# A change to a kernel

A Trainium2 kernel in raw Bass. Each change is traced through the code before it is run; then its result is given, and at the end why.

## The inputs

From the reference program:

~~~python
kernel_name = 'mk_audio_tower_d2_tok_audfeat512_r4_019aff'
~~~

The reference program's inputs, by name, type and shape:

~~~text
x: float32 [32, 500, 64]
L0_tok_weight: float32 [128, 192]
L0_tok_bias: float32 [1, 128]
L0_attn_theta_log: float32 [256]
L0_attn_nu_log: float32 [256]
L0_attn_gamma_log: float32 [256]
L0_attn_B_re: float32 [256, 128]
L0_attn_B_im: float32 [256, 128]
L0_attn_C_re: float32 [128, 256]
L0_attn_C_im: float32 [128, 256]
L0_attn_D: float32 [128, 128]
L0_ffn_gate_weight: float32 [16, 128]
L0_ffn_w1: float32 [16, 512, 128]
L0_ffn_w2: float32 [16, 128, 512]
L1_attn_Wq: float32 [128, 128]
L1_attn_Wk: float32 [128, 128]
L1_attn_Wv: float32 [128, 128]
L1_attn_Wo: float32 [128, 128]
L1_attn_idx_sample: int32 [38]
L1_ffn_w1: float32 [64, 128, 256]
L1_ffn_b1: float32 [64, 256]
L1_ffn_w2: float32 [64, 256, 128]
L1_ffn_b2: float32 [64, 128]
L1_ffn_router_w: float32 [128, 64]
L1_ffn_router_b: float32 [64]
~~~

## The kernel

This version passes the check below. Parts that the changes do not touch are left out, as marked.

~~~python
from contextlib import ExitStack
import concourse.bass as bass
from concourse import mybir
ALU = mybir.AluOpType
ACT = mybir.ActivationFunctionType
X = mybir.AxisListType.X
F32 = mybir.dt.float32
F16 = mybir.dt.float16
BF16 = mybir.dt.bfloat16
I32 = mybir.dt.int32
U32 = mybir.dt.uint32
B, L, D = 32, 166, 128
T = B * L
HALF = L // 2
NT = 2 * B
CH = 2 * L
NC = T // CH
# ... lines 18 to 21 left out
E0, FF0 = 16, 512
FC = FF0 // 128
E1, FF1, TOP1 = 64, 256, 42
HC = FF1 // 128
# ... lines 26 to 29 left out
GE, NG = 16, 4
TW, CW = 128, 384
NTW, NCW = 42, 14
TP = NTW * TW
WB = 896
NWB = TP // WB
LIFT = 16.0
ST = 384
NST = (2 * T + E0 * (ST - 1)) // ST
SHARE = 1.0 / 64
# ... lines 40 to 58 left out
    return nc.values_load_multi_w_load_instructions(cells, engines=[eng.engine], min_val=low, max_val=high)[1]
# ... lines 60 to 62 left out
    for _ in range(WARM):
        nc.tensor.matmul(k.bank[:, 7, :], k.sel[:, 0, :], k.sel[:, 0:4, :].rearrange("p a b -> p (a b)"), start=True, stop=True)
STEP = 4
LC = -(-L // STEP)
GB = 8
GC = GB * LC
NGR = B // GB
GTOK = GB * L
GT = -(-GTOK // TW)
KEPT = 3
PASSES = tuple((m, min(m + 3, GT)) for m in range(0, GT, 3))
TIMES = LC + STEP - 1
TABLE_ANGLE = 60
class RecurrenceTables:
    def __init__(self, nc, k, ctx):
        def sb(name, shape, dt=F32):
            return ctx.enter_context(nc.sbuf_tensor(f"lru_{name}", shape, dt))
# ... lines 80 to 94 left out
        self.w_out = sb("w_out", [128, STEP + 1, 2, 2, 128])
        self.b_turned = sb("b_turned", [128, 2, 3, 128])
        self.on_diag = sb("on_diag", [128, 2, 2, STEP, 128])
        self.w_in = sb("w_in", [128, 2, 2, STEP, 128])
# ... lines 99 to 110 left out
        self.done = k.semaphore("lru_tables_ready")
# ... lines 112 to 124 left out
    def pool_diagonals(self, pool, ident):
        pool.wait_ge(self.factors_made, 1)
        shape = [128, 2 * STEP, 128]
# ... lines 128 to 139 left out
    def act_turned_inputs(self, act):
        act.wait_ge(self.gammas, 1)
        act.wait_ge(self.b_product, 1)
        for p in range(2):
            turned = self.k.bank[:, 7, 2 * p * 128:(2 * p + 2) * 128]
            self.nc.scalar.activation(self.b_turned[:, p, 0:2].rearrange("p q d -> p (q d)"), turned, ACT.Copy,
                                      scale=self.par[:, 2, p:p + 1]).then_inc(self.done, 1)
# ... lines 147 to 151 left out
    def dve_tables(self, dve, made, count):
# ... lines 153 to 160 left out
        def exponential(out, x, cols):
# ... lines 162 to 168 left out
            src, dst = w[4], w[5]
            for c in (1.0 / 720, 1.0 / 120, 1.0 / 24, 1.0 / 6, 0.5, 1.0):
                step(v.scalar_tensor_tensor(dst, src, c, w[3], ALU.add, ALU.mult))
                src, dst = dst, src
# ... lines 173 to 216 left out
    def dve_out_tables(self, dve):
        v, work, w_out, w_cr, factor = self.nc.vector, self.work, self.w_out, self.w_cr, self.factor
# ... lines 219 to 232 left out
def constants_and_tokens(nc, k, x, w_tok, bias, tables):
    with ExitStack() as ctx:
        xs = ctx.enter_context(nc.sbuf_tensor("xs", [KT, 2, T], F32))
# ... lines 236 to 239 left out
        w_in = k.semaphore("tok_w_in")
# ... lines 241 to 244 left out
        made = k.semaphore("const_made")
        MADE = 8
        block = ctx.enter_context(nc.Block())
        @block.sync
        def _(sp):
            tables.sync_parameters(sp)
            sp.dma_start(wt[:], w_tok).then_inc(w_in, 16)
            sp.dma_start(bs[:], bias).then_inc(w_in, 16)
            for p in range(parts):
                cols = slice(p * per * CH, (p + 1) * per * CH)
                sp.dma_start(xs[:, :, cols], x[:, :, cols]).then_inc(x_in[p], 16)
                if p == 1:
                    tables.sync_weights(sp)
        @block.gpsimd
        def _(pool):
# ... lines 260 to 284 left out
        def _(pe):
            pe.wait_ge(w_in, 32)
            for p in range(parts):
                pe.wait_ge(x_in[p], 16)
                for cc in range(per):
                    c = p * per + cc
                    if c >= 4:
                        pe.wait_ge(h_ready, c - 3)
                    for q in range(2):
                        last = nc.tensor.matmul(k.bank[:, c % 4, 0:CH], wt[:, q, :], xs[:, q, c * CH:(c + 1) * CH],
                                                start=(q == 0), stop=(q == 1))
                    last.then_inc(prod, 1)
                if p == parts - 2:
                    pe.wait_ge(made, MADE)
                    tables.pe_turn_inputs(pe)
        @block.vector
        def _(dve):
            tables.dve_tables(dve, made, MADE)
        @block.scalar
        def _(act):
            act.wait_ge(w_in, 32)
            for c in range(NC):
                act.wait_ge(prod, c + 1)
                nc.scalar.activation(k.h[:, c * CH:(c + 1) * CH], k.bank[:, c % 4, 0:CH], ACT.Identity,
                                     bias=bs[:]).then_inc(h_ready, 1)
                if c == NC // 2:
                    tables.act_sines(act)
            tables.act_turned_inputs(act)
DEEP, AHEAD = 4, 3
class Statistics:
    def __init__(self, nc, k, ctx, name, width, tile, count, first, sq=None):
        self.nc, self.k = nc, k
        self.width, self.tile, self.count, self.first = width, tile, count, first
        self.per = width // tile
        self.tiles = count * self.per
        if sq is None:
            sq = ctx.enter_context(nc.sbuf_tensor(f"{name}_sq", [128, DEEP, width], F32))
        self.sq = sq
        self.st = ctx.enter_context(nc.sbuf_tensor(f"{name}_st", [tile, 4, self.tiles], F32))
        self.mean = k.semaphore(f"{name}_mean")
        self.centred = k.semaphore(f"{name}_centred")
        self.squared = k.semaphore(f"{name}_squared")
        self.var = k.semaphore(f"{name}_variance")
        self.root = k.semaphore(f"{name}_root")
        self.step = k.semaphore(f"{name}_step")
        self.ready = k.semaphore(f"{name}_rstd_ready")
# ... lines 331 to 419 left out
def norm_statistics(nc, k, name, table):
    with ExitStack() as ctx:
        stats = Statistics(nc, k, ctx, name, CH, HALF, NC, NC // 2)
        block = ctx.enter_context(nc.Block())
        @block.tensor
        def _(pe):
            stats.pe_most(pe)
            stats.pe_last(pe)
        @block.vector
        def _(dve):
            stats.dve_most(dve)
            stats.dve_begin(dve, 1)
            stats.dve_end(dve, 1)
        @block.scalar
        def _(act):
            stats.act_most(act, table)
            stats.act_root(act, 1)
# ... lines 437 to 440 left out
class Routing:
    def __init__(self, nc, k, ctx):
        def sb(name, shape, dt=F32):
            return ctx.enter_context(nc.sbuf_tensor(f"ro_{name}", shape, dt))
        self.nc, self.k = nc, k
        self.owner_i = sb("owner_i", [1, NST], I32)
        self.row_i = sb("row_i", [1, NST], I32)
        self.fill_i = sb("fill_i", [1, E0], I32)
        self.owned = sb("owned", [NST, 2, E0])
        self.sent = [k.semaphore(f"ro_rows_sent{p}") for p in range(2)]
        self.filled = k.semaphore("ro_ends_filled")
        self.rt = k.hc[0:E0, :]
    def begin(self, ctx, on_diag, work, va, room):
        nc, k = self.nc, self.k
        def sb(name, shape, dt=F32):
            return ctx.enter_context(nc.sbuf_tensor(f"ro_{name}", shape, dt))
        def sem(name):
            return k.semaphore(f"ro_{name}")
# ... lines 459 to 466 left out
        self.raw = room[:, cut:cut + 2 * GT * (128 + E0)].bitcast(F32).rearrange("p (n d) -> p n d", n=GT)
# ... lines 468 to 472 left out
        self.scale = sb("scale", [128, GT])
# ... lines 474 to 500 left out
        self.made = sem("made")
# ... lines 502 to 511 left out
        self.first = sem("rows_first")
# ... lines 513 to 520 left out
        self.kept = sem("weights_kept")
# ... lines 522 to 532 left out
    def token_bank(self, r, b):
        bank = (4 * r + b) % 2 if r < NGR - 1 else 2 + b
        m, end = PASSES[b]
# ... lines 536 to 576 left out
    def pe_products(self, pe, r, b, y_added, u_ready):
# ... lines 578 to 589 left out
        first, end = PASSES[b]
# ... lines 591 to 600 left out
    def pe_turn(self, pe, n):
# ... lines 602 to 605 left out
        first, end = PASSES[b]
# ... lines 607 to 614 left out
    def act_raw(self, act, r):
        sc = self.nc.scalar
        def keep(b):
            n = len(PASSES) * r + b
            first, end = PASSES[b]
# ... lines 620 to 623 left out
        def squares(b):
# ... lines 625 to 648 left out
    def act_keep(self, act, n):
        k, (r, b) = self.k, divmod(n, len(PASSES))
        first, end = PASSES[b]
# ... lines 652 to 672 left out
    def dve_choose(self, dve, r):
        v = self.nc.vector
        shape = [128, GT, E0]
# ... lines 676 to 686 left out
        v.scalar_tensor_tensor(self.mask[:].rearrange("p e n -> p n e"), self.left[:, :, 0:E0], CUT,
                               self.valid[:].unsqueeze(2).broadcast_to(shape), ALU.is_le, ALU.mult).then_inc(self.counted, 1)
# ... lines 689 to 697 left out
    def dve_place(self, dve, r):
        v, width = self.nc.vector, E0 * GT
        shape = [128, E0, GT]
# ... lines 701 to 722 left out
    def dve_tables(self, dve):
        v = self.nc.vector
        count, whole, ends, start, coef, share = (self.few[:, q] for q in range(6))
        rows, used = self.owner[:, 1], self.owner[:, 2]
        wide = [128, NST, E0 - 1]
# ... lines 728 to 746 left out
        self.link(dve, v.tensor_scalar(count, count, 1.0, None, ALU.max))
# ... lines 748 to 750 left out
        self.link(dve, v.reciprocal(share, count))
        v.tensor_tensor(self.owned[:, 0], self.owned[:, 0], share[0:NST], ALU.mult).then_inc(self.owned_made, 1)
BIG = float(1 << 20)
def recurrence(nc, k, tables, routing):
    a = k.a
    with ExitStack() as ctx:
        def sb(name, shape, dt=F32):
            return ctx.enter_context(nc.sbuf_tensor(f"lru_{name}", shape, dt))
        def sem(name):
            return k.semaphore(f"lru_{name}")
        w_out, w_in, lags, decay, b_turned, on_diag = (tables.w_out, tables.w_in, tables.lags, tables.decay, tables.b_turned,
                                                       tables.on_diag)
        PERG = NC // NGR
        UB = NGR
        diag = sb("diag", [128, 2, 4, HALF])
        ut = sb("ut", [128, UB, STEP, GC])
# ... lines 767 to 769 left out
        xc = sb("xc", [128, 2, GC])
        xsn = sb("xs", [128, 2, GC])
        state_of = sb("state", [128, 2, 2, 2, GB, LC + 1])
        piece = E0 * FF0 // NC
        room = k.weights[:, 1].rearrange("p a b -> p (a b)")
# ... lines 775 to 781 stand in the diff
        blank = sem("blank")
        in_product = sem("in_tables_product")
        lag_product = sem("lag_tables_product")
# ... lines 785 to 792 left out
        y_ready = sem("y_ready")
        y_added = sem("y_added")
        raw_in = [sem(f"w0_in{p}") for p in range(2)]
        w_high, w_wide = (sem(f"w0_{n}") for n in ("high", "wide"))
        block = ctx.enter_context(nc.Block())
        w0_first, w0_second = mixture.w0_parts
        @block.sync
        def _(sp):
            routing.sync_start(sp)
            for p in range(NC):
# ... lines 803 to 810 stand in the diff
            def diagonal(c):
                if c >= 2:
                    pool.wait_ge(spread, c - 1)
                g.tensor_tensor(diag[:, c % 2], k.ident[:, 0:HALF].unsqueeze(1).broadcast_to([128, 4, HALF]),
                                k.rstd[:, 4 * c:4 * c + 4].unsqueeze(2).broadcast_to([128, 4, HALF]),
                                ALU.mult).then_inc(diag_ready, 1)
            for c in range(2):
                diagonal(c)
            for c in range(2, NC):
                diagonal(c)
                if c == PERG + 1:
                    routing.pool_start(pool)
            for r in range(NGR):
                routing.pool_send(pool, r)
            mixture.pool_clear(pool)
        @block.scalar
        def _(act):
            sc = nc.scalar
            for p in range(2):
                act.wait_ge(in_product, p + 1)
                sc.activation(w_in[:, p].rearrange("p q m d -> p q (m d)"), k.bank[:, 2 + 2 * p:4 + 2 * p, :], ACT.Copy).then_inc(in_ready, 1)
            def widen(n):
                j, cols = n % 2, slice(n * piece, (n + 1) * piece)
                act.wait_ge(raw_in[j], 16 * (n // 2 + 1))
                sc.activation(w0_first[:, cols], wst[:, j, :], ACT.Copy).then_inc(w_high, 1)
                if n >= 2:
                    act.wait_ge(k.w0_split, n - 1)
                sc.activation(wide[:, j], wst[:, j, :], ACT.Copy, scale=1.0 / SHARE).then_inc(w_wide, 1)
            act.wait_ge(lag_product, 1)
            sc.activation(lags[:].rearrange("p j d -> p (j d)"), k.bank[:, 6, :], ACT.Copy).then_inc(lag_ready, 1)
# ... lines 841 to 853 left out
        def _(dve):
# ... lines 855 to 870 left out
            def state_part(g, p):
# ... lines 872 to 889 left out
                v.tensor_tensor(by_step(xc[:]), by_step(gs[:]), tab(cos, p), ALU.mult).then_inc(back, 1)
                v.tensor_tensor(by_step(xsn[:]), by_step(gs[:]), tab(sin, p), ALU.mult).then_inc(back, 1)
                dve.wait_ge(back, 2 * m + 2)
                if g >= 2:
                    dve.wait_ge(y_ready, STEP * (g - 1))
                for q, op in enumerate((ALU.subtract, ALU.add)):
                    v.tensor_tensor(state_of[:, g % 2, p, q, :, 1:], xc[:, q].rearrange("p (b s) -> p b s", b=GB),
                                    xsn[:, 1 - q].rearrange("p (b s) -> p b s", b=GB), op).then_inc(state, 1)
            def add(g, i):
                n = STEP * g + i
                steps = LC if i < L % STEP else LC - 1
                dve.wait_ge(y_ready, n + 1)
# ... lines 902 to 904 left out
            def split(n):
                cols = slice(n * piece, (n + 1) * piece)
                dve.wait_ge(w_high, n + 1)
                dve.wait_ge(w_wide, n + 1)
                v.scalar_tensor_tensor(w0_second[:, cols], w0_first[:, cols], 1.0 - 1.0 / SHARE, wide[:, n % 2], ALU.mult,
                                       ALU.add).then_inc(k.w0_split, 1)
            v.memset(ut[:], 0.0).then_inc(blank, 1)
            v.memset(state_of[:, :, :, :, :, 0:1], 0.0).then_inc(blank, 1)
# ... lines 913 to 953 left out
        def _(pe):
# ... lines 955 to 986 left out
            def output(g, i):
# ... lines 988 to 999 left out
                last.then_inc(y_ready, 1)
# ... lines 1001 to 1037 left out
            mixture.pe(pe)
class Normed:
    def __init__(self, nc, k, ctx, name, width=CH, tile=HALF):
        self.nc, self.k = nc, k
        self.width, self.tile, self.tiles = width, tile, width // tile
        self.diag = ctx.enter_context(nc.sbuf_tensor(f"{name}_diag", [128, 2, self.tiles, tile], F32))
        self.ut = ctx.enter_context(nc.sbuf_tensor(f"{name}_ut", [128, 2, width], F32))
        self.diag_ready = k.semaphore(f"{name}_diag_ready")
        self.spread = k.semaphore(f"{name}_rstd_spread")
        self.u_ready = k.semaphore(f"{name}_u_ready")
    def pool_diagonal(self, pool, c, j, stats):
        k, shape = self.k, [128, self.tiles, self.tile]
        pool.wait_ge(stats.ready, stats.part_of(c) + 1)
        pool.wait_ge(self.spread, c + 1)
        self.nc.gpsimd.tensor_tensor(
            self.diag[:, j], k.ident[:, 0:self.tile].unsqueeze(1).broadcast_to(shape),
            k.rstd[:, bass.ts(c, self.tiles)].unsqueeze(2).broadcast_to(shape), ALU.mult).then_inc(self.diag_ready, 1)
# ... lines 1055 to 1060 left out
    def dve_apply(self, dve, c, j):
        dve.wait_ge(self.spread, c + 3)
        self.nc.vector.tensor_tensor(self.ut[:, j, :], self.k.hc[:, bass.ts(c, self.width)], self.k.bank[:, j, 0:self.width],
                                     ALU.mult).then_inc(self.u_ready, 1)
# ... lines 1065 to 1071 stand in the diff
    def dve_sets(self, n):
        return n - n // self.BY_ACT
    def wait_summed(self, eng, n):
        if self.act_sums(n):
# ... lines 1076 to 1082 stand in the diff
        states = state_of.rearrange("p a b c d e -> p (a b c d e)")
        self.hsum = states[:, 0:FC * E0 * E0].rearrange("p (f x) -> p f x", f=FC)
# ... lines 1085 to 1091 stand in the diff
        self.silu = sem("silu_ready")
        self.summed = sem("silu_summed")
        self.parts_turned = sem("tile_sums_turned")
        self.parts_kept = sem("tile_sums_kept")
        self.by_expert = sem("expert_sums")
        self.gathered = sem("expert_gathered")
        self.y_ready = sem("y_ready")
        self.y_kept = sem("y_kept")
        self.out = sem("out_ready")
# ... lines 1101 to 1108 stand in the diff
        return self.span(c).stop - self.span(c).start
    def set_banks(self, j):
# ... lines 1111 to 1122 stand in the diff
            rows += load_rows(self.nc, sp, routing.row_i[0:1, first:min(first + 16, NST)], 0, SPARE)
        sp.wait_ge(routing.filled, 16 * (E0 + 1))
        for q, groups in enumerate((1, NGR - 1)):
            sp.wait_ge(routing.sent[q], 16 * 2 * groups * GT)
        for j in range(NST):
# ... lines 1128 to 1135 stand in the diff
        g.memset(self.ym[:], 0.0).then_inc(self.cleared, 1)
    def act(self, act):
        load_table(self.nc, self.k, 1, ACT.Silu)
# ... lines 1139 to 1148 left out
    def dve(self, dve):
# ... lines 1150 to 1159 left out
        v.tensor_copy(self.hsum[:, :, 0:E0 * E0:E0 + 1], k.bank[:, 1, 0:FC * E0].rearrange("p (f e) -> p f e", f=FC)).then_inc(self.gathered, 1)
        dve.wait_ge(self.y_ready, 1)
# ... lines 1162 to 1165 left out
    def pe(self, pe):
        t, k, routing = self.nc.tensor, self.k, self.routing
        FP, PARTS, SETS, RING = self.FP, self.PARTS, self.SETS, self.RING
        pe.wait_ge(k.w0_split, NC)
        pe.wait_ge(routing.slots, NGR)
        pe.wait_ge(routing.kept, NGR * len(PASSES))
        pe.wait_ge(routing.owners, 1)
        for j in range(NST):
# ... lines 1174 to 1176 left out
            pe.wait_ge(self.x_in[j % RING], 16 * (j // RING + 1))
            for f in range(FC):
# ... lines 1179 to 1181 left out
                for m in range(2):
                    last = t.matmul(self.set_banks(n)[:, f % FP], self.w0_parts[m][:, bass.ds(expert * FF0 + f * 128, 128)],
                                    self.xt[:, j % RING, m], start=(m == 0), stop=(m == 1))
                if f % FP == FP - 1:
                    last.then_inc(self.up, 1)
        pe.wait_ge(k.w2_in, 16 * 4)
        pe.wait_ge(self.silu, PARTS * NST)
        pe.wait_ge(self.summed, self.dve_sets(PARTS * NST))
        for f in range(FC):
# ... lines 1191 to 1194 left out
        for f in range(FC):
            last = t.matmul(k.bank[:, 1, f * E0:(f + 1) * E0], self.part_t[:, f * 128:(f + 1) * 128], routing.owned[:, 0], start=True, stop=True)
        last.then_inc(self.by_expert, 1)
# ... lines 1198 to 1204 stand in the diff
        for c in range(NCW):
            if c >= 4:
                pe.wait_ge(self.added, c - 3)
            t.matmul(k.bank[:, c % 4, 0:self.size(c)], self.ym[:], k.hc[:, self.span(c)], start=True, stop=True).then_inc(self.out, 1)
class Choice:
    def __init__(self, nc, k, ctx):
        def sb(name, shape, dt=F32):
            return ctx.enter_context(nc.sbuf_tensor(f"ch_{name}", shape, dt))
        self.nc, self.k = nc, k
        self.cand = sb("cand", [128, L + 8])
        self.best = sb("best", [128, 8])
        self.chosen = sb("chosen", [128, L])
        self.count = sb("count", [128, L])
        self.rank = sb("rank", [128, 2, L], BF16)
        self.rank_t = sb("rank_t", [HALF, 2, 2 * 128])
        self.measures = k.semaphore("ch_measures_turned")
        self.step = k.semaphore("ch_step")
        self.counted = k.semaphore("ch_counted")
        self.turned = k.semaphore("ch_counts_turned")
        self.kept = k.semaphore("ch_counts_kept")
        self.n = 0
# ... lines 1226 to 1229 left out
    def pe_measures(self, pe, g, m_all, cols):
# ... lines 1231 to 1246 left out
    def dve_number(self, dve, g):
# ... lines 1248 to 1253 left out
        v.tensor_tensor(self.count[:], self.count[:], self.chosen[:], ALU.mult).then_inc(self.counted, 1)
        dve.wait_ge(self.counted, g + 1)
        v.tensor_copy(self.rank[:, g], self.count[:]).then_inc(self.kept, 1)
# ... lines 1257 to 1262 left out
    def dve_keep(self, dve, g, cols):
        dve.wait_ge(self.turned, g + 1)
        self.nc.vector.tensor_copy(self.rank_t[:, :, g * 128:(g + 1) * 128],
                                   self.k.bank[0:HALF, 6, cols:cols + 256].rearrange("p (a b) -> p a b", a=2)).then_inc(self.kept, 1)
def sparse_attention(nc, k, spent):
    a = k.a
    with ExitStack() as ctx:
        def sb(name, shape, dt=F32):
            return ctx.enter_context(nc.sbuf_tensor(f"at_{name}", shape, dt))
        def sem(name):
            return k.semaphore(f"at_{name}")
        GR = HG * NU
        q_all = k.weights[0:HALF, 1].bitcast(F32).rearrange("p a b -> p (a b)").rearrange("p (n d) -> p n d", n=NT)
        kt_all = k.hc
        v_all = sb("v_all", [HALF, NT, 128])
# ... lines 1278 to 1281 left out
        uline = sb("uline", [HALF, NU])
# ... lines 1283 to 1286 left out
        made = sem("made")
        step = sem("choose_step")
        step_pe = sem("choose_product")
# ... lines 1290 to 1297 stand in the diff
            kx = sb1("kx", [HALF, 2, 4, 128])
            idx = sb1("idx", [HALF, NS], I32)
            pos = sb1("pos", [HALF, 3, NS])
            line = sb1("line", [HALF, 2])
            pick = sb1("pick", [HALF, 2, NS + 1])
            ksm = sb1("ksm", [128, 2, NH, NS + 1])
            peak = sb1("peak", [HALF, 2, NH])
            m_all = sb1("m_all", [HALF, 2, 2 * 128])
# ... lines 1306 to 1318 left out
            block = first.enter_context(nc.Block())
            def exists(c):
                return not isinstance(c, int) or 0 <= c < NC
            def chunks(eng, work):
                for c in range(2):
                    work(c, c)
                with eng.Fori(1, NC // 2 - 1) as i:
                    for j in range(2):
                        work(2 * i + j, j)
                for c in range(NC - 2, NC):
                    work(c, c % 2)
            SPLIT, CHOICE_COLS = NC // 2, 128
            TAKE, COUNT = SPLIT + 1, NC - 2
            def score_bank(j, q):
                return k.bank[0:HALF, 7 if q % 2 else 1 - j, 0:NH * (NS + 1)]
            @block.sync
            def _(sp):
                sp.dma_start(idx[:], a["idx"].partition_broadcast(HALF)).then_inc(small_in, 16)
# ... lines 1337 to 1355 stand in the diff
                g.memset(hmt[:], 1.0).then_inc(made, 1)
                g.memset(expand[:], 0.0).then_inc(made, 1)
                pool.wait_ge(made, 4)
# ... lines 1359 to 1369 left out
            @block.scalar
            def _(act):
                def work(c, j):
                    act.wait_ge(qt_ready, c + 1)
                    if exists(c - 2):
                        act.wait_ge(sc_ready, 4 * (c - 1))
                    nc.scalar.activation(qt[:, j], k.bank[:, 2, 0:CH], ACT.Copy).then_inc(q_copied, 1)
                    act.wait_ge(kt_ready, c + 1)
                    nc.scalar.activation(kt_all[:, chunk(c)], k.bank[:, 3, 0:CH], ACT.Copy).then_inc(kt_copied, 1)
                    if exists(c - 2):
                        act.wait_ge(ks_ready, 2 * (c - 1))
                    for q in range(4):
                        act.wait_ge(tok_ready, 4 * c + q + 1)
                        for m, dst in enumerate((q_all[:, bass.ds(4 * c + q, 1), :].rearrange("p a b -> p (a b)"),
                                                 v_all[:, bass.ds(4 * c + q, 1), :].rearrange("p a b -> p (a b)"),
# ... lines 1385 to 1390 stand in the diff
                act.wait_ge(step_pe, 1)
                nc.scalar.activation(v_mean[:], k.bank[:, 2, 0:B], ACT.Copy, scale=1.0 / L)
            @block.vector
            def _(dve):
# ... lines 1395 to 1418 left out
                stats.dve_most(dve, places)
                def normed(c, j):
# ... lines 1421 to 1425 left out
                    v.tensor_reduce(u_sum[:, bass.ts(c, 2)], ut[:, j].rearrange("p (b l) -> p b l", b=2), X,
                                    ALU.add).then_inc(u_summed, 1)
                def work(c, j):
# ... lines 1429 to 1434 left out
                    if isinstance(c, int) and c == TAKE:
                        choice.dve_take(dve, 0, CHOICE_COLS)
                    if isinstance(c, int) and c == COUNT:
                        choice.dve_keep(dve, 0, CHOICE_COLS)
                    for q in range(4):
# ... lines 1440 to 1443 left out
                        dve.wait_ge(sc_ready, m + 1)
                        v.tensor_reduce(peak[:, q % 2], sc[:, :, 0:NS], X, ALU.max).then_inc(peaked, 1)
# ... lines 1446 to 1451 stand in the diff
                            choice.dve_number(dve, 0)
                normed(0, 0)
                normed(1, 1)
                stats.dve_begin(dve, 1)
                stats.dve_end(dve, 1)
# ... lines 1457 to 1461 left out
                for c in range(SPLIT, NC):
                    work(c, c % 2)
            @block.tensor
            def _(pe):
                t = nc.tensor
                def query(c, j):
# ... lines 1468 to 1470 left out
                    t.matmul(k.bank[:, 2, 0:CH], w_qk[:, 0], ut[:, j], start=True, stop=True).then_inc(qt_ready, 1)
                def key(c, j):
                    if exists(c - 1):
                        pe.wait_ge(kt_copied, c)
                    t.matmul(k.bank[:, 3, 0:CH], w_qk[:, 2], ut[:, j], start=True, stop=True).then_inc(kt_ready, 1)
# ... lines 1476 to 1495 left out
                def work(c, j):
# ... lines 1497 to 1504 left out
                    if isinstance(c, int) and c == COUNT + 1:
                        pe.wait_ge(choice.kept, 2)
# ... lines 1507 to 1535 left out
                pe.wait_ge(u_summed, NC)
                pe.wait_ge(q_copied, NC)
# ... lines 1538 to 1541 left out
def attend(nc, k, q_all, kt_all, v_all, v_mean, w_o, hmu, choice, expand, uline, urow, hmt):
    with ExitStack() as ctx:
        def sb(name, shape, dt=F32):
            return ctx.enter_context(nc.sbuf_tensor(f"att_{name}", shape, dt))
        def sem(name):
            return k.semaphore(f"att_{name}")
# ... lines 1548 to 1580 left out
        block = ctx.enter_context(nc.Block())
# ... lines 1582 to 1585 left out
                for x in range(U):
                    step(U * i + x, x)
        def exists(b):
# ... lines 1589 to 1598 stand in the diff
            def exponentials(b, x):
                if not exists(b):
                    return
# ... lines 1602 to 1607 left out
            def turned_copy(b, x):
# ... lines 1609 to 1613 left out
                s.activation(pt[:, x % 2].rearrange("p a b -> p (a b)"), k.bank[0:HALF, 3, 0:4 * GR], ACT.Copy).then_inc(pt_ready, 1)
# ... lines 1615 to 1621 left out
            def step(b, x):
                if exists(b):
                    if exists(b - 2):
                        act.wait_ge(gathered, b - 1)
                    s.activation(qs[:, x % 2], q_all[:, bass.ts(b, 2), :], ACT.Copy).then_inc(staged, 1)
# ... lines 1627 to 1635 left out
        def _(dve):
# ... lines 1637 to 1644 left out
            def one_hots(b, x):
# ... lines 1646 to 1654 left out
                for half in range(2):
                    v.tensor_tensor(oh[:, x % 2, half].rearrange("p (h u) -> p h u", h=NH),
                                    rank_t[:, half, bass.ts(b, NH)].unsqueeze(2).broadcast_to([HALF, NH, NU]),
                                    uline[:].unsqueeze(1).broadcast_to([HALF, NH, NU]), ALU.is_equal).then_inc(onehot, 1)
# ... lines 1659 to 1718 left out
        def _(pe):
# ... lines 1720 to 1807 left out
            pe.wait_ge(choice.kept, 3)
# ... lines 1809 to 1815 left out
                values(b - 2, b - 2)
                scatter(b - 2, b - 2)
                turn(b - 1, b - 1)
# ... lines 1819 to 1825 stand in the diff
            return ctx.enter_context(nc.sbuf_tensor(f"ew_{name}", shape, dt))
        self.nc, self.k = nc, k
        self.raw = sb("raw", [128, 2, PIECE])
        self.left = sb("left", [128, PIECE])
        self.made = sb("made", [128, 2, 2, PIECE], F16)
        self.raw_in = [k.semaphore(f"ew_raw_in{p}") for p in range(2)]
        self.rounded = k.semaphore("ew_rounded")
        self.raw_read = k.semaphore("ew_raw_read")
        self.widened = k.semaphore("ew_widened")
        self.split = k.semaphore("ew_split")
    def place(self, n):
        mat, cols = n % GROUP // PIECES, slice(n % PIECES * PIECE, (n % PIECES + 1) * PIECE)
        if n < GROUP:
            return self.k.weights[:, 0, 2 * mat:2 * mat + 2, cols]
        return self.made[:, n % 2]
    def sync_load(self, sp, n):
        src = self.k.a["e_w1"] if n % GROUP < PIECES else self.k.a["e_w2"]
        if n >= 2:
            sp.wait_ge(self.raw_read, n - 1)
        first = n // GROUP * GE * HC * 128 + n % PIECES * PIECE
        sp.dma_start(self.raw[:, n % 2, :], src[:, first:first + PIECE]).then_inc(self.raw_in[n % 2], 16)
    def sync_keep(self, sp, n):
        if n < GROUP:
            return
# ... lines 1850 to 1864 stand in the diff
            raw, left, out = self.raw[:, n % 2, :], self.left[:], self.place(n)
            pool.wait_ge(self.raw_in[n % 2], 16 * (n // 2 + 1))
            if n - 2 >= GROUP:
                pool.wait_ge(self.k.kept_out[n % 2], 16 * ((n - GROUP) // 2))
            g.tensor_copy(out[:, 0], raw).then_inc(self.rounded, 1)
            pool.wait_ge(self.rounded, n + 1)
            if n:
                pool.wait_ge(self.split, n)
            g.tensor_tensor(left, raw, out[:, 0], ALU.subtract).then_inc(self.raw_read, 1)
            pool.wait_ge(self.raw_read, n + 1)
# ... lines 1875 to 1880 stand in the diff
        def sb(name, shape, dt=F32):
            return ctx.enter_context(nc.sbuf_tensor(f"m1_{name}", shape, dt))
        def sem(name):
            return k.semaphore(f"m1_{name}")
# ... lines 1885 to 1889 left out
        PARTS_Y = ((0, 4), (4, TB))
# ... lines 1891 to 1893 left out
        ut = norm.ut
        router = sb("router", [128, E1])
        rb = sb("rb", [128, E1])
        b1 = sb("b1", [128, E1, HC])
        b2 = sb("b2", [E1, 128])
        u_first = sb("u_first", [128, TP], F16)
        u_second = sb("u_second", [128, TP], F16)
# ... lines 1901 to 1911 left out
        squares = h0[:].rearrange("p a b c -> p (a b c)").bitcast(F32)[:, 0:DEEP * CW].rearrange("p (n c) -> p n c", n=DEEP)
        stats = Statistics(nc, k, ctx, "n4", CW, TW, NCW, 6, squares)
# ... lines 1914 to 1930 left out
        up = [sem(f"up{c}") for c in range(HC)]
        gelu = [sem(f"gelu{c}") for c in range(HC)]
        first_of = [sem(f"hidden_first{c}") for c in range(HC)]
        second_of = [sem(f"hidden_second{c}") for c in range(HC)]
        passed_pool = sem("pool_passed")
        y_ready = [sem(f"y_ready{q}") for q in range(2)]
# ... lines 1937 to 1941 left out
        block = ctx.enter_context(nc.Block())
# ... lines 1943 to 1953 left out
        def _(sp):
            for dst, src in ((router[:], a["router"]), (rb[:], a["router_b"].partition_broadcast(128)), (b1[:], a["e_b1"]),
                             (b2[:], a["e_b2"])):
                sp.dma_start(dst, src).then_inc(small_in, 16)
            def weights(grp):
                if grp >= 2:
                    sp.wait_ge(y_ready[1], (grp - 1) * NWB * GE + KEEP)
                for m in range(4):
                    sp.dma_start(k.weights[:, grp % 2, m], k.kept[grp - 1, :, m]).then_inc(group_in, 16)
            def store(tb):
                cols = slice(tb * WB, min((tb + 1) * WB, T))
                sp.wait_ge(h_added, tb + 1)
                sp.dma_start(out[:, cols], k.h[:, cols]).then_inc(stored, 16)
            for grp in range(1, NG):
                weights(grp)
            for tb in range(NWB):
                store(tb)
            sp.wait_ge(stored, 16 * NWB)
        @block.gpsimd
        def _(pool):
# ... lines 1974 to 1977 left out
            def u_lows(c):
                pool.wait_ge(u_high, c + 1)
                g.tensor_tensor(u_second[:, span(c)], ut[:, c % 2], u_first[:, span(c)], ALU.subtract).then_inc(u_low, 1)
# ... lines 1981 to 2004 left out
        def _(act):
# ... lines 2006 to 2063 left out
        def _(dve):
# ... lines 2065 to 2157 left out
        def _(pe):
# ... lines 2159 to 2209 left out
            def down_of(grp, tb, e, q):
                it = number(grp, tb, e)
                start, end = PARTS_Y[q]
# ... lines 2213 to 2279 left out
def audio_tower(nc, a, out):
    k = Kernel()
    k.a = a
    with ExitStack() as ctx:
        def sb(name, shape, dt=F32):
            return ctx.enter_context(nc.sbuf_tensor(name, shape, dt))
        early = []
        def semaphore(name):
            early.append(nc.alloc_semaphore(name=name))
            return early[-1]
        k.semaphore = lambda name: ctx.enter_context(nc.semaphore(name))
        k.bank = ctx.enter_context(nc.psum_tensor("bank", [128, 8, 512], F32))
# ... lines 2292 to 2300 left out
        k.weights = sb("weights", [128, 2, 4, GE * HC * 128], F16)
        k.w0_split = k.semaphore("w0_split")
        k.w2_in = k.semaphore("w0_down_in")
        k.slots = nc.dram_tensor("expert_slots", (SPARE + ST, 2 * 128), F16, kind="Internal").ap()
        k.kept = nc.dram_tensor("expert_factors", (NG - 1, 128, 4, GE * HC * 128), F16, kind="Internal").ap()
        k.comb = nc.dram_tensor("expert_shares", (E1, TP), F32, kind="Internal").ap()
        k.kept_out = [k.semaphore(f"expert_factors_out{p}") for p in range(2)]
# ... lines 2308 to 2359 left out
~~~

## The check

Each version is built for the chip and then run in the instruction-level simulator with its race detector on. The run must end, and the outputs must be finite and agree with the reference within bounds. A version can fail by a data race, a semaphore race, a deadlock, NaN or inf, wrong values, a read of memory that it has not written, or a refusal by the build. The simulator fills memory that was never written with NaN and refuses most reads of bytes that still belong to an earlier tile.

## Change 1, to the kernel above

~~~diff
--- before.py
+++ after.py
@@ -775,7 +775,7 @@
         raw_room, room = room[:, 8 * piece:], room[:, 0:8 * piece].bitcast(F32).rearrange("p (a b c) -> p a b c", a=2, b=2)
         wst, wide = room[:, 0], room[:, 1]
         routing.begin(ctx, on_diag[:], tables.work[:], va[:], raw_room)
-        mixture = FirstMixture(nc, k, routing, ut[:], state_of[:], xc[:], xsn[:])
+        mixture = FirstMixture(nc, k, routing, w_in[:], w_out[:], ut[:], state_of[:], xc[:], xsn[:])
         diag_ready = sem("diag_ready")
         spread = sem("rstd_spread")
         u_ready = sem("u_ready")
@@ -803,8 +803,9 @@
                 if p >= 2:
                     sp.wait_ge(w_wide, p - 1)
                 sp.dma_start(wst[:, p % 2, :], a["w1"][:, p * piece:(p + 1) * piece]).then_inc(raw_in[p % 2], 16)
+            mixture.sync_second(sp, y_ready)
             routing.sync_fill(sp)
-            mixture.sync(sp, y_ready)
+            mixture.sync(sp)
         @block.gpsimd
         def _(pool):
             g = nc.gpsimd
@@ -1065,7 +1066,6 @@
 class FirstMixture:
     RING, SETS, PARTS = 8, 4, 2
     FP = FC // PARTS
-    W2_AT = (3, 8, 13)
     BY_ACT = 6
     def act_sums(self, n):
         return n % self.BY_ACT == self.BY_ACT - 1
@@ -1076,7 +1076,7 @@
             eng.wait_ge(self.silu, n + 1)
         else:
             eng.wait_ge(self.summed, self.dve_sets(n + 1))
-    def __init__(self, nc, k, routing, ut, state_of, xc, xsn):
+    def __init__(self, nc, k, routing, w_in, w_out, ut, state_of, xc, xsn):
         def sem(name):
             return k.semaphore(f"m0_{name}")
         self.nc, self.k, self.routing = nc, k, routing
@@ -1085,7 +1085,6 @@
         self.ym = states[:, FC * E0 * E0:FC * E0 * E0 + 128]
         self.part = xc.rearrange("p q c -> p (q c)")[:, 0:NST * FC].rearrange("p (n f) -> p n f", f=FC)
         self.part_t = xsn.rearrange("p q c -> p (q c)")[0:NST, 0:FC * 128]
-        self.xt = ut.rearrange("p g i c -> p (g i c)")[:, 0:self.RING * ST].bitcast(F16).rearrange("p (n m t) -> p n m t", n=self.RING, m=2)
         self.cleared = sem("outputs_cleared")
         self.x_in = [sem(f"x_in{p}") for p in range(self.RING)]
         self.up = sem("up_ready")
@@ -1101,8 +1100,12 @@
         self.added = sem("out_added")
         w0 = k.weights[:, 0].rearrange("p a b -> p (a b)")
         self.w0_parts = w0[:, 0:E0 * FF0], w0[:, E0 * FF0:]
-        k.w0_down = k.weights[:, 1].bitcast(F32).rearrange("p a b -> p (a b)")
-        self.w2 = k.w0_down.rearrange("p (e f d) -> p e f d", e=E0, f=FC)
+        quarter = E0 * FC * 128 // 4
+        flat_ut = ut.rearrange("p g i c -> p (g i c)")
+        homes = (k.weights[:, 1].bitcast(F32).rearrange("p a b -> p (a b)")[:, 0:quarter], w_in.rearrange("p a b c d -> p (a b c d)"),
+                 w_out.rearrange("p a b c d -> p (a b c d)")[:, 0:quarter], flat_ut[:, self.RING * ST:self.RING * ST + quarter])
+        self.xt = flat_ut[:, 0:self.RING * ST].bitcast(F16).rearrange("p (n m t) -> p n m t", n=self.RING, m=2)
+        self.w2 = [home.rearrange("p (e f d) -> p e f d", e=E0 // 4, f=FC) for home in homes]
     def span(self, c):
         return slice(c * CW, min((c + 1) * CW, T))
     def size(self, c):
@@ -1111,12 +1114,14 @@
         return self.k.bank[:, self.FP * (j % self.SETS):self.FP * (j % self.SETS) + self.FP, 0:ST]
     def sync_down(self, sp, q):
         es = slice(q * E0 // 4, (q + 1) * E0 // 4)
-        sp.dma_start(self.w2[:, es], self.k.a["w2"][:, es]).then_inc(self.k.w2_in, 16)
-    def sync(self, sp, outputs_made):
+        sp.dma_start(self.w2[q], self.k.a["w2"][:, es]).then_inc(self.k.w2_in, 16)
+    def sync_second(self, sp, outputs_made):
+        sp.wait_ge(outputs_made, NC)
+        sp.wait_ge(self.k.w0_split, NC)
+        for q in range(4):
+            self.sync_down(sp, q)
+    def sync(self, sp):
         k, routing = self.k, self.routing
-        sp.wait_ge(outputs_made, NC)
-        sp.wait_ge(k.w0_split, NC)
-        self.sync_down(sp, 0)
         sp.wait_ge(routing.rows_made, 1)
         rows = []
         for first in range(0, NST, 16):
@@ -1128,8 +1133,6 @@
             if j >= self.RING:
                 sp.wait_ge(self.up, self.PARTS * (j - self.RING + 1))
             sp.dma_start_transpose(self.xt[:, j % self.RING], k.slots[bass.ds(rows[j], ST), :]).then_inc(self.x_in[j % self.RING], 16)
-            if j in self.W2_AT:
-                self.sync_down(sp, 1 + self.W2_AT.index(j))
     def pool_clear(self, pool):
         g = self.nc.gpsimd
         g.memset(self.hsum[:], 0.0).then_inc(self.cleared, 1)
@@ -1198,7 +1201,7 @@
         pe.wait_ge(self.gathered, 1)
         for f in range(FC):
             for x in range(E0):
-                last = t.matmul(k.bank[0:E0, 7, 0:128], self.hsum[:, f, x * E0:(x + 1) * E0], self.w2[:, x, f, :],
+                last = t.matmul(k.bank[0:E0, 7, 0:128], self.hsum[:, f, x * E0:(x + 1) * E0], self.w2[x // 4][:, x % 4, f, :],
                                 start=(x == 0 and f == 0), stop=(x == E0 - 1 and f == FC - 1))
         last.then_inc(self.y_ready, 1)
         pe.wait_ge(self.y_kept, 1)
@@ -1290,8 +1293,10 @@
         with ExitStack() as first:
             def sb1(name, shape, dt=F32):
                 return first.enter_context(nc.sbuf_tensor(f"at_{name}", shape, dt))
+            k.late_weights = LateWeights(nc, k, first)
             norm = Normed(nc, k, first, "at")
-            stats = Statistics(nc, k, first, "n3", CH, HALF, NC, NC // 2)
+            squares = k.late_weights.room[:, 0:DEEP * CH].rearrange("p (n c) -> p n c", n=DEEP)
+            stats = Statistics(nc, k, first, "n3", CH, HALF, NC, NC // 2, squares)
             ut = norm.ut
             w_qk = sb1("w_qk", [128, 3, 128])
             qt = sb1("qt", [128, 2, CH])
@@ -1337,19 +1342,32 @@
                 for q, name in enumerate(("wq", "wv", "wk")):
                     sp.dma_start(w_qk[:, q], a[name]).then_inc(small_in, 16)
                 sp.dma_start(w_o[:], a["wo"]).then_inc(small_in, 16)
-                k.expert_weights.sync_pieces(sp, *PIECES_SAMPLE)
+                k.expert_weights.sync_load(sp, 0)
+                k.expert_weights.sync_load(sp, 1)
+                sp.wait_ge(stats.var, NC + DEEP)
+                k.late_weights.sync_load(sp, 0)
+                k.late_weights.sync_load(sp, 1)
+                for n in range(2 * GROUP):
+                    for s in range(2):
+                        k.late_weights.sync_load(sp, 2 * n + 2 + s)
+                        k.late_weights.sync_keep(sp, 2 * n + s)
+                    if n:
+                        k.expert_weights.sync_keep(sp, n - 1)
+                    if 1 <= n < 2 * GROUP - 1:
+                        k.expert_weights.sync_load(sp, n + 1)
+                k.late_weights.sync_kept(sp)
+                k.expert_weights.sync_keep(sp, 2 * GROUP - 1)
             @block.gpsimd
             def _(pool):
                 g = nc.gpsimd
                 nc.clear_and_free_semaphores(spent)
                 g.iota(line[:], [[HALF, 2]], base=0, channel_multiplier=1,
                        allow_small_or_imprecise_dtypes=True).then_inc(made, 1)
-                first, end = PIECES_SAMPLE
                 for c in range(NC):
                     norm.pool_diagonal(pool, c, c % 2, stats)
                     if c:
-                        k.expert_weights.pool_pieces(pool, first + c - 1, first + c)
-                k.expert_weights.pool_pieces(pool, first + NC - 1, end)
+                        k.expert_weights.pool_pieces(pool, c - 1, c)
+                k.expert_weights.pool_pieces(pool, NC - 1, NC)
                 g.iota(uline[:], [[1, NU]], base=1, channel_multiplier=0, allow_small_or_imprecise_dtypes=True)
                 g.iota(urow[:, 0:1], [[0, 1]], base=0, channel_multiplier=1,
                        allow_small_or_imprecise_dtypes=True).then_inc(made, 1)
@@ -1385,6 +1403,8 @@
                                                  kx[:, j, q])):
                             last = nc.scalar.activation(dst, k.bank[0:HALF, 4 + q % 2, m * 128:(m + 1) * 128], ACT.Copy)
                         last.then_inc(kx_copied, 1)
+                        if q % 2:
+                            k.late_weights.act_piece(act, c, q // 2)
                 stats.act_most(act, 5)
                 stats.act_root(act, 1)
                 chunks(act, work)
@@ -1446,6 +1466,8 @@
                         dve.wait_ge(peaked, m + 1)
                         v.tensor_tensor(m_all[:, q % 2, bass.ds((2 * c + q // 2) * NH, NH)], peak[:, q % 2],
                                         sc[:, :, NS:NS + 1].rearrange("p a b -> p (a b)"), ALU.subtract).then_inc(measured, 1)
+                        if q % 2:
+                            k.late_weights.dve_piece(dve, c, q // 2)
                         if isinstance(c, int) and TAKE <= c <= TAKE + NU // 8 and q == 1:
                             choice.dve_round(dve, c - TAKE == NU // 8)
                         if isinstance(c, int) and c == COUNT - 1 and q == 3:
@@ -1589,10 +1611,7 @@
             return not isinstance(b, int) or 0 <= b < B
         @block.sync
         def _(sp):
-            k.expert_weights.sync_pieces(sp, *PIECES_ATTEND)
-        @block.gpsimd
-        def _(pool):
-            k.expert_weights.pool_pieces(pool, *PIECES_ATTEND)
+            k.expert_weights.sync_kept(sp)
         @block.scalar
         def _(act):
             s = nc.scalar
@@ -1819,7 +1838,8 @@
 PIECES = 4
 PIECE = GE * HC * 128 // PIECES
 GROUP = 2 * PIECES
-PIECES_SAMPLE, PIECES_ATTEND = (0, 2 * GROUP), (2 * GROUP, NG * GROUP)
+HALF_PIECE = PIECE // 2
+PIECES_POOL, PIECES_LATE = (0, 2 * GROUP), (2 * GROUP, NG * GROUP)
 class ExpertWeights:
     def __init__(self, nc, k, ctx):
         def sb(name, shape, dt=F32):
@@ -1850,15 +1870,9 @@
         mat, cols = n % GROUP // PIECES, slice(n % PIECES * PIECE, (n % PIECES + 1) * PIECE)
         sp.wait_ge(self.split, n + 1)
         sp.dma_start(self.k.kept[n // GROUP - 1, :, 2 * mat:2 * mat + 2, cols], self.made[:, n % 2]).then_inc(self.k.kept_out[n % 2], 16)
-    def sync_pieces(self, sp, first, end):
-        self.sync_load(sp, first)
-        for n in range(first, end):
-            if n + 1 < end:
-                self.sync_load(sp, n + 1)
-            self.sync_keep(sp, n)
-        if end == NG * GROUP:
-            for p in range(2):
-                sp.wait_ge(self.k.kept_out[p], 16 * (NG - 1) * GROUP // 2)
+    def sync_kept(self, sp):
+        for p in range(2):
+            sp.wait_ge(self.k.kept_out[p], 16 * GROUP // 2)
     def pool_pieces(self, pool, first, end):
         g = self.nc.gpsimd
         for n in range(first, end):
@@ -1875,6 +1889,54 @@
             g.tensor_scalar(left, left, 1.0 / SHARE, 1.0, ALU.mult, ALU.mult).then_inc(self.widened, 1)
             pool.wait_ge(self.widened, n + 1)
             g.tensor_tensor(out[:, 1], left, out[:, 0], ALU.add).then_inc(self.split, 1)
+class LateWeights:
+    def __init__(self, nc, k, ctx):
+        def sb(name, shape, dt=F32):
+            return ctx.enter_context(nc.sbuf_tensor(f"lw_{name}", shape, dt))
+        self.nc, self.k = nc, k
+        self.room = sb("room", [128, 5 * HALF_PIECE])
+        self.raw = self.room[:, 0:2 * HALF_PIECE].rearrange("p (j n) -> p j n", j=2)
+        self.wide = self.room[:, 2 * HALF_PIECE:3 * HALF_PIECE]
+        self.made = self.room[:, 3 * HALF_PIECE:].bitcast(F16).rearrange("p (j q n) -> p j q n", j=2, q=2)
+        self.raw_in = [k.semaphore(f"lw_raw_in{p}") for p in range(2)]
+        self.kept_out = [k.semaphore(f"lw_kept_out{p}") for p in range(2)]
+        self.rounded = k.semaphore("lw_rounded")
+        self.raw_read = k.semaphore("lw_raw_read")
+        self.split = k.semaphore("lw_split")
+        self.first, self.end = PIECES_LATE
+        self.count = 2 * (self.end - self.first)
+    def sync_load(self, sp, i):
+        if i >= self.count:
+            return
+        n = self.first + i // 2
+        src = self.k.a["e_w1"] if n % GROUP < PIECES else self.k.a["e_w2"]
+        if i >= 2:
+            sp.wait_ge(self.raw_read, i - 1)
+        first = n // GROUP * GE * HC * 128 + n % PIECES * PIECE + i % 2 * HALF_PIECE
+        sp.dma_start(self.raw[:, i % 2, :], src[:, first:first + HALF_PIECE]).then_inc(self.raw_in[i % 2], 16)
+    def sync_keep(self, sp, i):
+        n = self.first + i // 2
+        start = n % PIECES * PIECE + i % 2 * HALF_PIECE
+        mat, cols = n % GROUP // PIECES, slice(start, start + HALF_PIECE)
+        sp.wait_ge(self.split, i + 1)
+        sp.dma_start(self.k.kept[n // GROUP - 1, :, 2 * mat:2 * mat + 2, cols], self.made[:, i % 2]).then_inc(self.kept_out[i % 2], 16)
+    def sync_kept(self, sp):
+        for p in range(2):
+            sp.wait_ge(self.kept_out[p], 16 * self.count // 2)
+    def act_piece(self, act, c, s):
+        follows = not isinstance(c, int) or c
+        act.wait_ge(self.raw_in[s], 16 * c + 16)
+        if follows:
+            act.wait_ge(self.kept_out[s], 16 * c)
+        self.nc.scalar.activation(self.made[:, s, 0], self.raw[:, s], ACT.Copy).then_inc(self.rounded, 1)
+        if s or follows:
+            act.wait_ge(self.split, 2 * c + s)
+        self.nc.scalar.activation(self.wide, self.raw[:, s], ACT.Copy, scale=1.0 / SHARE).then_inc(self.raw_read, 1)
+    def dve_piece(self, dve, c, s):
+        dve.wait_ge(self.rounded, 2 * c + s + 1)
+        dve.wait_ge(self.raw_read, 2 * c + s + 1)
+        self.nc.vector.scalar_tensor_tensor(self.made[:, s, 1], self.made[:, s, 0], 1.0 - 1.0 / SHARE, self.wide, ALU.mult,
+                                            ALU.add).then_inc(self.split, 1)
 def second_mixture(nc, k, out):
     a = k.a
     with ExitStack() as ctx:
~~~

### Trace

**Step 1. The hunks.**
- recurrence: `FirstMixture` also receives `w_in[:]` and `w_out[:]`.
- Sync block: `mixture.sync_second(sp, y_ready)` now precedes `routing.sync_fill(sp)`, and `mixture.sync(sp)` takes no semaphore.
- FirstMixture: `W2_AT` and `k.w0_down` go. `w2` becomes four homes: `k.weights[:, 1]`, `w_in`, `w_out`, and `ut` above the ring. `xt` keeps its place.
- PE: the down operand becomes `self.w2[x // 4][:, x % 4, f, :]`.
- Attention: new `LateWeights` (a room and seven semaphores). The n3 squares lie in the room.
- Attention sync: a hand-interleaved list of loads and keeps. Pool now makes pieces 0 to 15 only.
- ACT and DVE: `act_piece` and `dve_piece` after q = 1 and q = 3.
- attend: pieces are gone from sync and Pool; `sync_kept` remains.

**Step 2. Do the four homes fit?** `quarter` is 16·4·128/4 = 2048 fp32. `w_in` is 2·2·4·128 = 2048, exact. `w_out` is 5·2·2·128 = 2560, cut to 2048. `ut` is 4·4·336 = 5376; the ring takes 8·384 = 3072 and the home ends at 5120. Each home reshapes to [128, 4, 4, 128], matching `a["w2"][:, es]`. Expert x = 15 reads `w2[3][:, 3]`. All are fp32 in SBUF, legal as moving operands.

**Step 3. Is anything in home 0 still live?** Its bytes are fp16 columns 0:4096 of `weights[:, 1]`; `piece` is 512, so this is exactly `room[:, 0:8 * piece]`, which holds `wst` and `wide`. The routing's raw room begins at 4096. `sp.wait_ge(self.k.w0_split, NC)` follows the sixteenth split, and each split waits for `w_high` and `w_wide`, so both ACT reads of `wst` and the DVE read of `wide` have ended.

**Step 4. Are w_in, w_out and ut still read?** `y_ready` rises once per `output(g, i)`, 4·4 = 16 = NC. The Trainium skill's TensorE page states that matmuls complete in program order, so 16 covers preceding recurrence matmuls. The routing is given `on_diag`, `work`, `va` and the raw room, none of these three. Part of `add` is left out; its printed wait is on the bank result. No printed line reads `ut` after the last output.

**Step 5. Can the earlier wait on SP block what it waits for?** SP now issues `sync_fill` only after 16 outputs and 16 splits. All 16 `w1` loads come before. The printed wait on `filled` is in `mixture.sync`, later on SP. The bodies of `sync_fill` and `pool_send` are left out. No printed producer of an output or split waits for the fill. PE's `w2_in` target of 64 is met by four DMAs, none behind that PE wait.

**Step 6. The room.** PIECE = 16·2·128/4 = 1024, HALF_PIECE = 512, room = 2560 fp32 = 10240 B. The removed squares were 4·332·4 = 5312 B, so growth is 4928 B; the total cannot be formed from the printed tensors. Squares need 1328 columns and overlap `raw` (0:1024) and part of `wide` (1024:1536), not `made` (1536:2560). The fp16 view has 2048 = 2·2·512 elements.

**Step 7. Do squares end before raw is loaded?** `sp.wait_ge(stats.var, NC + DEEP)` must mean 16 products above a start of DEEP = 4. The incrementing lines are left out. The same style appears in `Normed`: `spread, c + 3` after the spread of c implies two initial increments. An unprimed `var` would hang SP, but nothing printed shows that. ACT writes `wide` only behind `raw_in`, hence behind this wait too.

**Step 8. Late sequence by hand.** `count` = 32. Loads 0 and 1 are issued. At n = 0: load 2 waits raw_read 1, keep 0 waits split 1, load 3 waits raw_read 2, keep 1 waits split 2. At n = 7: load 16 waits 15, keep 14 waits 15. At n = 15: loads 32 and 33 return, keeps 30 and 31 wait 31 and 32.
ACT at c = 0, s = 0 waits raw_in[0] 16, rounds, makes `wide`. At s = 1 it waits split 1, protecting `wide`. At c = 1, s = 0 it waits raw_in 32, kept_out 16, split 2. At c = 15, s = 1: 256, 240, 31. DVE waits rounded and raw_read 2c+s+1. The keep of piece i−2 is complete before `made` is rewritten: ACT's wait passes on to DVE through `rounded`. Load i+2 needs raw_read i+1, raised by the second ACT read of that slot, after ACT's raw_in wait; the count is not mixed with a later DMA.

**Step 9. Expert sequence.** Loads 0 and 1, then load n+1 for n = 1..14, gives 2..15. Keep n−1 acts from n = 9. Piece 10 waits kept_out[0] 16 from keep 8, issued at n = 9. `sync_kept` expects 64 per parity: four DMAs each. Pool piece n−1 needs diagonal n, whose wait on `spread` concerns chunk n−2. SP issues load 2n+2 before waiting for that piece, so ACT's next chunk is fed.

**Step 10. Does ACT waiting for DVE close a cycle?** Piece (c, 1) on ACT waits for DVE piece (c, 0), behind `sc_ready` 4c+2. ACT has already issued all four `kx_copied` of chunk c. If PE makes the c scores before needing ACT's chunk c+1 copies, it runs. If PE needs token q = 2 of chunk c+1 before scoring q = 1 of chunk c, a cycle results. The PE body is left out; a lookahead interleaved by q still runs, since the first two tokens of c+1 need only chunk c's copies. This remains a possible hang, not a shown one.

**Step 11. Values and destinations.** `made·(1−64) + 64·raw` equals Pool's `64(raw−made)+made` up to fp32 rounding. Pieces 16..31 go to kept[1] and kept[2], pieces 8..15 to kept[0]; column starts of 0 or 512 within the piece match the source offsets. Copy belongs to every table set, so ACT's new operations cost no wrong function. Operands sit in SBUF and start at partition 0.

**Step 12. Lifetimes.** `k.late_weights.sync_kept(sp)` waits 256 per parity inside the block, before the room is released. Expert keep 15 may run into attend, but its buffer is outside `first`, and attend waits for it. Group loads in the second mixture come after both. Seven further semaphores are added; the total is not printed.

**Step 13. Weighing.** No printed fault was found. The riskiest new access is the early `w2` DMA into `ut`, `w_in` and `w_out`, closed by `sp.wait_ge(outputs_made, NC)`. The residual risks are a hang from the hidden PE order or the `var` count, then space or semaphore count. The forecast is that the version passes.

Verdict before the run: it passes the check (chance of passing: 75 in 100).

### Result

The version passed the check. It also gave the right result on a Trainium2 chip.

## Why change 1 passed

A near version failed with a data race:

~~~text
RaceCondition: Single-core race (core 0)
WRITE(att_qs) without proper synchronization with prior op READ(lw_room) that updates lw_kept_out1 to 256, but this WRITE only waited on lw_kept_out1 >= 240. The prior op is SDMA packets on HWDGE queue of SP (qSPDynamicHW) engines 0,1,2,3,4,5,6,7,8,9,10,11,12,13,14,15 (#185 on engine 0).
Prior Instruction I-7009 :  SP DMACopy wait:S[lw_split]>=32 out=[dt.float16@expert_factors_set+4206080:[[16384, 128], [4096, 2], [1, 512]]] in=[dt.float16@lw_room_set+4096:[[5120, 128], [512, 2], [1, 512]]] queue=qSPDynamicHW mode=Copy oob_is_err=True cce_op=AluOpType.bypass single_packet=False ant_dge_precooked=True  update:S[lw_kept_out1]+=16
[cut]
~~~

From that version to this one:

~~~diff
--- before.py
+++ after.py
@@ -1356,4 +1356,5 @@
                     if 1 <= n < 2 * GROUP - 1:
                         k.expert_weights.sync_load(sp, n + 1)
+                k.late_weights.sync_kept(sp)
                 k.expert_weights.sync_keep(sp, 2 * GROUP - 1)
             @block.gpsimd
@@ -1612,5 +1613,4 @@
         def _(sp):
             k.expert_weights.sync_kept(sp)
-            k.late_weights.sync_kept(sp)
         @block.scalar
         def _(act):
~~~

Attention's buffers are freed before `attend` allocates its own, so the last store out of `lw_room` could easily outlive its memory. `LateWeights` takes its room from the `first` stack. Its last keep, i = 31, waits `split` 32 and then reads `made[:, 1]` by DMA. The line that holds is `k.late_weights.sync_kept(sp)`, placed in the attention block. It waits 16 · 32 // 2 = 256 on each `lw_kept_out`, so both slots are stored out before the block ends.

The near version had that call in `attend`'s SP program. Its message names I-7009, whose `wait:S[lw_split]>=32` and slot-1 source (offset 4096 in fp16 elements) are keep 31. The DMA raises `lw_kept_out1` to 256, but the write of `att_qs` was covered only to 240. That is the wait of `act_piece` at c = 15, `16 * c`. ACT fills `qs` in `attend`, and a wait on SP in the same block orders nothing for ACT.

The rule comes from the message and agrees with the DMA page: only the full completion count shows that a DMA has finished. That the end of a block joins the engines is likely, inferred from the passing run.

The expert keep of piece 15 may still be in flight in `attend`. Its buffer is not in `first`, and `k.expert_weights.sync_kept(sp)` waits for it there.

The trace in hindsight. The forecast was right. Step 12 decided it: "waits 256 per parity inside the block, before the room is released" is the very line whose move made the near version race. Step 13 ranked the early `w2` DMA as riskiest instead. Step 4 (`add`), step 5 (`sync_fill`, `pool_send`), step 7 (`var` increments) and step 10 (PE order) rested on left-out lines. Steps 6 and 12 left the space and semaphore totals open. The result settles these doubts: the build had room, `NC + DEEP` is reached, no cycle closed, and no race was found on `ut`, `w_in` or `w_out`. Step 10's possible hang is not in the passing version.

To carry over. When a DMA reads a buffer that is freed at the end of a scope, check that its full completion count is waited for before the scope ends. A wait placed on SP in the next block does not order another engine's write to the reused bytes.
